# A change to a kernel

A Trainium2 kernel in raw Bass. Each change is traced through the code before it is run; then its result is given, and at the end why.

## The inputs

From the reference program:

~~~python
kernel_name = 'mk_flamingo_gated_d1_seqx_r2_279a30'
~~~

The reference program's inputs, by name, type and shape:

~~~text
x: float32 [8, 512, 512]
ctx_1024: float32 [8, 512, 512]
mask_SxS2_bk1: bool [512, 512]
g_xattn: float32 [1]
g_ffn: float32 [1]
L0_xattn_q_w: float32 [512, 512]
L0_xattn_q_b: float32 [512]
L0_xattn_k_w: float32 [512, 512]
L0_xattn_k_b: float32 [512]
L0_xattn_v_w: float32 [512, 512]
L0_xattn_v_b: float32 [512]
L0_xattn_o_w: float32 [512, 512]
L0_xattn_o_b: float32 [512]
L0_ffn_W_r: float32 [512, 512]
L0_ffn_W_k: float32 [512, 512]
L0_ffn_W_v: float32 [512, 512]
L0_ffn_mu_r: float32 [512]
L0_ffn_mu_k: float32 [512]
~~~

## The kernel

This version passes the check below. Parts that the changes do not touch are left out, as marked.

~~~python
from contextlib import ExitStack
import concourse.bass as bass
from concourse import mybir
F32 = mybir.dt.float32
F32R = mybir.dt.float32r
BF16 = mybir.dt.bfloat16
U8 = mybir.dt.uint8
I32 = mybir.dt.int32
ALU = mybir.AluOpType
ACT = mybir.ActivationFunctionType
P = 128
B, S, D = 8, 512, 512
NH, HD = 16, 32
CH = D // P
TT = S // P
GH = P // HD
GROUPS = NH // GH
TILES = GH * TT
EPS = 1e-5
SCALE = 1.0 / float(HD) ** 0.5
MASKED = 2.0 ** 100
RSQRT_MAGIC = float(0x5F3759DF)
NEWTON = 3
TERMS = 3
END = TILES + 1
def parts(kind, n, *steps):
    return {step: [(kind, n, part, len(steps))] for part, step in enumerate(steps)}
PE_SIDE = [
    parts("K", 2, *range(0, 6)) | parts("V", 1, *range(6, 12)) | parts("Q", 2, *range(12, 17)),
    parts("Q", 3, *range(0, 6)) | parts("K", 3, *range(6, 12)) | parts("V", 2, *range(12, 17)),
    parts("V", 3, *range(0, 6)) | parts("Q", 4, *range(6, 12)) | parts("K", 4, *range(12, 17)),
# ... lines 32 to 38 stand in the diff
    for c in range(GROUPS):
        for step, items in pe_side[c].items():
            for kind, n, part, of in items:
                if part == of - 1:
                    at = step + 1 + (lag if kind != "V" else 0)
                    table[c].setdefault(at if at < TILES else END, []).append((kind, n))
# ... lines 45 to 52 left out
            (then, 0, 14): ("spread", 0), (then, 1, 10): ("xT", 2), (then, 1, 12): ("xT", 3)}
def stats_at(nb):
    return ((0, 0, 1), (0, 0, 3), (0, 0, 5), (0, 0, 7)) if nb == 1 else (
        (nb - 2, 3, 7), (nb - 2, 3, 9), (nb - 1, 0, 3), (nb - 1, 0, 5))
# ... lines 57 to 63 stand in the diff
                      for pe_side in (PE_SIDE_FIRST, PE_SIDE))
PE_SIDES = [PE_SIDE_FIRST, PE_SIDE]
ORDER_LAST = [item for item in ORDER if item not in NEXT_BATCH]
ORDERS = [PROLOGUE, ORDER_FIRST] + [ORDER] * (B - 2) + [ORDER_LAST]
S_BANKS, SIDE_BANKS = 3, 2
SM_RING, P_RING = 4, 4
AHEAD_S, AHEAD_P = 3, 2
# ... lines 71 to 74 left out
UM = UNIT // P
# ... lines 76 to 80 left out
def build(nc, x, ctxT, mask, g_xattn, g_ffn, wq, bq, wk, bk, wv, bv, wo, bo, wr, wkk, wvv, mur, muk, ident_d, xT_d, out,
# ... lines 82 to 85 left out
    def sem(name):
        return keep.enter_context(nc.semaphore(name))
    def sb(stack, name, shape, dt=F32):
        return stack.enter_context(nc.sbuf_tensor(name, shape, dt))
    with keep:
# ... lines 91 to 102 left out
        mv2 = sb(keep, "mv2", [P, UM, 2])
        var_eps2 = sb(keep, "var_eps2", [P, UM])
        newton2 = sb(keep, "newton2", [P, UM])
        rstd2 = sb(keep, "rstd2", [P, UM])
# ... lines 107 to 110 left out
        x_rows = sb(stage1, "x_rows", [P, TT, D])
        cT_raw = sb(stage1, "cT_raw", [P, CH, S])
        qk_hi = [sb(stage1, f"{n}_hi", [P, S], F32R) for n in "qk"]
        qk_lo = [sb(stage1, f"{n}_lo", [P, S], F32R) for n in "qk"]
        stack = [[sb(stage1, f"{n}_stack{s}", [3 * HD, GH, S], F32R) for n in "qk"] for s in range(2)]
        v_sb = sb(stage1, "v_sb", [P, TT, D])
        pT = sb(stage1, "pT", [P, GH, TT, S])
        neg_s = sb(stage1, "neg_s", [P, SM_RING, S])
        probs = sb(stage1, "probs", [P, P_RING, S])
        mask_big = sb(stage1, "mask_big", [P, TT, S], BF16)
# ... lines 121 to 125 left out
        stats = sb(stage1, "stats", [P, TT, 6])
        mv = sb(stage1, "mv", [P, TT, 2])
        var_eps = sb(stage1, "var_eps", [P, TT])
        newton = sb(stage1, "newton", [P, TT])
        rstd = sb(stage1, "rstd", [P, TT])
        mean_rstd = sb(stage1, "mean_rstd", [P, 2, TT])
        rden_rows = [ctx_sb[0:TILES, s, 0:P] for s in range(2)]
        mask_u8 = probs[:].rearrange("p r k -> p (r k)").bitcast(U8)[:, 0:TT * S].rearrange("p (t k) -> p t k", t=TT)
# ... lines 134 to 159 left out
        small_ld, bias_ld, bv_ld = sem("small_ld"), sem("bias_ld"), sem("bv_ld")
        ident_ld = sem("ident_ld")
        mask_ld = sem("mask_ld")
        w_ld = [sem(f"w_ld{n}") for n in range(3)]
        consts = sem("consts")
        mask_done = sem("mask_done")
        w_hi_done, w_lo_done = sem("w_hi_done"), sem("w_lo_done")
        x_ld, c_ld = sem("x_ld"), sem("c_ld")
        rows_ld, xT_ld = [sem("rows_ld0"), sem("rows_ld1")], [sem("xT_ld0"), sem("xT_ld1")]
# ... lines 169 to 175 stand in the diff
        copied = [[sem(f"{n}_copied_head{j}") for j in range(GH)] for n in "qk"]
        rows1_ld = sem("rows1_ld")
        pv_mm = sem("pv_mm")
        s_mm, s_min, p_exp, p_tr = sem("s_mm"), sem("s_min"), sem("p_exp"), sem("p_tr")
        pt_out = [sem("pt_out_dve"), sem("pt_out_act")]
        rden_ready, rden_st, rden_ld, ctx_done = sem("rden_ready"), sem("rden_st"), sem("rden_ld"), sem("ctx_done")
        ctx_st = [sem("ctx_st0"), sem("ctx_st1")]
        w2_ld = [sem("w2_ld0"), sem("w2_ld1")]
        w2_hi_done, w2_lo_done = sem("w2_hi_done"), [sem(f"w2_lo_done{n}") for n in range(4)]
# ... lines 185 to 192 stand in the diff
        relu_done, kact_done, kacthi_done, kactlo_done, recept_done = (
            sem("relu_done"), sem("kact_done"), sem("kacthi_done"), sem("kactlo_done"), sem("recept_done"))
        y_done, o_done = sem("y_done"), sem("o_done")
        out_st = [sem("out_st0"), sem("out_st1")]
        def number(b, item, kinds):
            at = 0 if b is None else b + 1
            before = sum(len([i for i in order if i[0] in kinds]) for order in ORDERS[:at])
            return before + [i for i in ORDERS[at] if i[0] in kinds].index(item)
        def side_no(b, item):
            return number(b, item, "CTKQVR")
        def side_bank_of(b, item):
            if item in T_ITEMS:
# ... lines 205 to 207 left out
            return side_bank[side_no(b, item) % SIDE_BANKS]
# ... lines 209 to 212 left out
        def done(number):
            return number + 1 + SIDE_BANKS
# ... lines 215 to 220 left out
        def where(c, i):
            c, i = c + i // TILES, i % TILES
            return c % 2, i // TT, i % TT
        def blocks(bank):
            return bank[:].rearrange("p (a t) -> p a t", a=TT)
        CHAIN = 3 + 4 * NEWTON
        block = keep.enter_context(nc.Block())
        @block.sync
        def _(sp):
            def load_x(b):
                sp.dma_start(x_rows[:], x[bass.ds(b * S, S), :].rearrange("(t p) c -> p t c", p=P)).then_inc(x_ld, 16)
            def load_ctx(b):
                if b == 1:
                    sp.wait_ge(bn_done, 2 * TT)
# ... lines 235 to 254 left out
            def copy_rows(which, j, bands, source):
                for band in bands:
                    sp.dma_start(stack[0][which][HD * band:HD * (band + 1), j, :].bitcast(F32),
                                 source[which][HD * j:HD * (j + 1), :].bitcast(F32)).then_inc(copied[which][j], 16)
            sp.wait_ge(side_done, done(side_no(None, ("C", CH - 1))))
            sp.dma_start(cT_raw[:], x[bass.ds(S, S), :].rearrange("(p t) c -> p t c", t=TT)).then_inc(rows1_ld, 16)
            sp.wait_ge(side_done, done(side_no(None, ("K", 0))))
            for j in range(GH):
# ... lines 263 to 269 stand in the diff
                which = "QK".index(kind)
                g = n if b is None else b * GROUPS + n
                sp.wait_ge(side_hi, hi_no(b, (kind, n)) + 1)
                sp.dma_start(qk_dram[g, which, 0], qk_hi[which][:].bitcast(F32)).then_inc(part_st[which][0], 16)
                sp.wait_ge(side_done, done(side_no(b, (kind, n))))
                sp.dma_start(qk_dram[g, which, 1], qk_lo[which][:].bitcast(F32)).then_inc(part_st[which][1], 16)
            def load_bands(g, kind):
                which = "QK".index(kind)
                sp.wait_ge(s_mm, (g - 1) * TILES + HEAD)
                for part in range(2):
                    sp.wait_ge(part_st[which][part], g * 16)
                    for band in range(BANDS):
                        if ((0, 0, 1), (0, 1, 0))[which][band] == part:
                            sp.dma_start(stack[g % 2][which][HD * band:HD * (band + 1), :, :].bitcast(F32),
                                         qk_dram[g, which, part].rearrange("(j d) t -> d j t", j=GH)).then_inc(
# ... lines 285 to 298 left out
            def store_rden(b, c):
                sp.wait_ge(side_done, done(side_no(b, ("R", c))))
                sp.dma_start(rden_dram[b * GROUPS + c].rearrange("(r q) -> r q", r=TILES),
                             rden_rows[c % 2]).then_inc(rden_st, 16)
            def spread_rden(g):
                sp.wait_ge(rden_st, (g + 1) * 16)
                sp.wait_ge(ctx_done, g)
                for j in range(GH):
                    sp.dma_start(rden_bc[j * HD:(j + 1) * HD, :],
                                 rden_dram[g:g + 1, j * S:(j + 1) * S].to_broadcast([HD, S])).then_inc(rden_ld, 16)
            def batch(b):
                more = not is_last(b)
                for c in range(GROUPS):
                    g = b * GROUPS + c
                    previous = (b, c - 1) if c else (b - 1, GROUPS - 1)
                    if c == 0:
                        store(*((b - 1, "Q", 5) if b else (None, "Q", 1)))
                    if c == 1:
                        store(b, "Q", 2)
                    if c == 2 and not more:
                        load_w2(0)
                    if c == 3 and more:
                        store(b, "K", 4)
                    if g:
                        store_rden(*previous)
                    if c == 0 and b == 0:
                        load_bands(1, "Q")
                        store(0, "K", 1)
                        load_bands(1, "K")
# ... lines 328 to 335 left out
                    if c == 0:
                        store(b, "K", 2)
                    if c == 1:
                        store(b, "Q", 3)
# ... lines 340 to 343 left out
                    if c == 1:
                        store(b, "K", 3)
                    if c == 2 and more:
                        store(b, "Q", 4)
                    if c == 3 and more:
                        store(b, "K", 5)
                    if c == 2 and not more:
                        load_unit(0, 0)
                        sp.wait_ge(side_mm, mm_no(b, ("V", 3)) + 1)
# ... lines 353 to 380 left out
        def _(pe):
            def one_term(part, dst, w_hi, w_lo, r_hi, r_lo, lhs, rhs):
                left, right = ((w_hi, r_lo), (w_lo, r_hi), (w_hi, r_hi))[part]
                for a in range(CH):
                    mm = nc.tensor.matmul(dst, lhs(left, a), rhs(right, a), start=(part == 0 and a == 0),
                                          stop=(part == TERMS - 1 and a == CH - 1))
                return mm
            def three_terms(*operands):
                for part in range(TERMS):
                    mm = one_term(part, *operands)
                return mm
            def share(total, part, of):
                return range(total * part // of, total * (part + 1) // of)
            def side(b, kind, n, part, of):
                item = (kind, n)
# ... lines 396 to 405 stand in the diff
                    pe.wait_ge(ct_lo, b * CH + (share(CH * TERMS, part, of)[-1]) // TERMS + 1)
                if kind == "T":
                    pe.wait_ge(xhat_done, n + 1)
                    for a in range(CH):
                        mm = nc.tensor.transpose(bank[:, a * P:(a + 1) * P], x_rows[:, n, a * P:(a + 1) * P], ident[:])
                if kind in "QK":
                    which = "QK".index(kind)
# ... lines 413 to 418 stand in the diff
                if kind == "V":
                    for at in share(2 * TERMS * CH, part, of):
                        k, term, a = at // (TERMS * CH), at // CH % TERMS, at % CH
                        keys = 2 * (n % 2) + k
                        left, right = ((act_hi[1], w1_lo[2]), (act_lo[1], w1_hi[2]), (act_hi[1], w1_hi[2]))[term]
                        mm = nc.tensor.matmul(bank[:, k * UNIT:(k + 1) * UNIT], left[:, a, keys * P:(keys + 1) * P],
                                              right[:, a, n // 2 * UNIT:(n // 2 + 1) * UNIT],
                                              start=(term == 0 and a == 0), stop=(term == TERMS - 1 and a == CH - 1))
                if kind == "R":
                    pe.wait_ge(rden_ready, b * GROUPS + n + 1 + HEAD)
                    mm = nc.tensor.transpose(bank[0:TILES, 0:P], rden[:], ident[:])
                if part == of - 1:
                    mm.then_inc(side_mm, 1)
            def scores(b, c, i):
                slot, j, q = where(c, i)
                g = b * GROUPS + c + i // TILES
                if g == 0 and i % TT == 0:
                    for heads in copied:
                        pe.wait_ge(heads[j], BANDS * 16)
                if g and i % TILES == 0:
                    for bands in stacked:
                        pe.wait_ge(bands, g * BANDS * 16)
                pe.wait_ge(s_min, tile_no(b, c, i) + 1)
                nc.tensor.matmul(s_bank[tile_no(b, c, i) % S_BANKS][:], stack[slot][0][:, j, q * P:(q + 1) * P],
                                 stack[slot][1][:, j, :], start=True, stop=True).then_inc(s_mm, 1)
            def transpose_probs(b, c, i):
                pe.wait_ge(p_exp, tile_no(b, c, i) + 1 + SM_RING)
                pe.wait_ge(pt_out[i % 2], b * (GROUPS * TILES // 2) + (c * TILES + i) // 2 + HEAD)
                for a in range(TT):
# ... lines 448 to 450 left out
            def context(b, c):
# ... lines 452 to 454 left out
                for a in range(TT):
                    for j in range(GH):
                        head = c * GH + j
                        mm = nc.tensor.matmul(pv_bank[j * HD:(j + 1) * HD, :], v_sb[:, a, head * HD:(head + 1) * HD],
                                              pT[:, j, a, :], start=(a == 0), stop=(a == TT - 1))
# ... lines 460 to 471 stand in the diff
                    for i in range(TILES):
                        if i and not (is_last(b) and c == GROUPS - 1 and i + AHEAD_S >= TILES):
                            scores(b, c, i + AHEAD_S)
                        for item in listed(PE_SIDES, b, c, i):
                            side(b, *item)
# ... lines 477 to 479 left out
                    for item in listed(PE_SIDES, b, c, TILES):
                        side(b, *item)
                    if is_last(b) and c == GROUPS - 1:
                        transposes(0, 0)
                    else:
                        scores(b, c, TILES + AHEAD_S)
                    side(b, "R", c, 0, 1)
                    context(b, c)
            def first_o_proj(at):
                m, part = at // TERMS, at % TERMS
                if at == 0:
                    pe.wait_ge(w2_lo_done[0], 1)
                    pe.wait_ge(c2_lo, 1)
                    pe.wait_ge(side_done, done(side_no(B - 1, ("R", GROUPS - 2))))
                mm = one_term(part, o_bank[m][:], c_hi, c_lo, w2_hi[0], w2_lo[0],
                              lambda w, a: w[:, a, m * P:(m + 1) * P], lambda r, a: r[:, a, :])
                if part == TERMS - 1:
                    mm.then_inc(o_mm, 1)
            def transposes(b, h):
# ... lines 499 to 503 left out
                for m in range(UM):
                    pe.wait_ge(xh_done, u * UM + m + 1)
                    for a in range(CH):
                        mm = nc.tensor.transpose(k_bank[m][:, a * P:(a + 1) * P], xh[:, m, a * P:(a + 1) * P], ident[:])
                    mm.then_inc(t_mm, 1)
# ... lines 509 to 527 left out
            def r_proj(b, h):
# ... lines 529 to 532 left out
                if u == 0:
                    pe.wait_ge(side_done, done(side_no(B - 1, ("R", GROUPS - 1))))
# ... lines 535 to 560 left out
        def _(act):
# ... lines 562 to 564 left out
            def side(b, kind, n):
                item = (kind, n)
                bank = side_bank_of(b, item)
                if kind in "VR":
                    return
                g = n if b is None else b * GROUPS + n
                if kind in "QK" and g == 1:
                    for heads in copied["QK".index(kind)]:
                        act.wait_ge(heads, BANDS * 16)
                if kind in "QK" and g > 1:
                    for stored in part_st["QK".index(kind)]:
                        act.wait_ge(stored, (g - 1) * 16)
                if kind == "C":
                    if n == 0:
                        act.wait_ge(c_ld, 16)
                    nc.scalar.copy(act_hi[1][:, n, :], cT_raw[:, n, :]).then_inc(side_hi, 1)
                    return
                act.wait_ge(side_mm, mm_no(b, item) + 1)
                if kind == "T":
                    nc.scalar.copy(act_hi[0][:, :, n * P:(n + 1) * P], blocks(bank)).then_inc(side_hi, 1)
                if kind in "QK":
                    which = "QK".index(kind)
                    bias = (bq_neg, bk_col)[which][:, n % 4:n % 4 + 1]
                    nc.scalar.activation(qk_hi[which][:], bank[:], ACT.Identity, bias=bias).then_inc(side_hi, 1)
            def load_rows(b, t):
                act.wait_ge(x_lo, (b - 1) * CH)
                if t >= 2:
                    act.wait_ge(bn_done, b * TT + t - 1)
                act.dma_start(x_rows[:, t % 2, :],
                              x[bass.ds(b * S, S), :].rearrange("(p t) c -> t p c", t=TT)[t]).then_inc(rows_ld[t % 2], 16)
            def load_xT(b, a):
                if b == 1:
                    act.wait_ge(side_done, done(side_no(None, ("T", TT - 1))))
                if b > 1 or a >= 2:
                    act.wait_ge(x_lo, (b - 1) * CH + (a - 1 if a >= 2 else 0))
# ... lines 600 to 606 stand in the diff
                act.dma_start(x_rows[:, 0:2, :].rearrange("p k t -> p (k t)"),
                              mr_dram[b:b + 1, :].to_broadcast([P, 2 * S])).then_inc(mr_ld, 16)
            def prepare(b, c, i):
                for nb in (b + 1, b + 2):
# ... lines 611 to 627 left out
                nc.scalar.activation(probs[:, i % P_RING, :], neg_s[:, i % SM_RING, :], ACT.Exp,
                                     bias=negmax[:, k:k + 1], scale=-1.0,
                                     accum_out=den[:, g, k:k + 1]).then_inc(p_exp, 1)
            def probs_out(b, c, i):
# ... lines 632 to 637 stand in the diff
                    act.wait_ge(bias_ld, 16 * 2)
                    nc.scalar.mul(bq_neg[:], bq_col[:], -SCALE).then_inc(consts, 1)
                    split_w(0)
                    split_w(2)
# ... lines 642 to 656 stand in the diff
                    probs_out(b, c, i)
            def batch(b):
                for c in range(GROUPS):
                    for i in range(TILES):
# ... lines 661 to 666 left out
                    for kind, n in listed(HI_SIDE, b, c, END):
                        side(b, kind, n)
# ... lines 669 to 684 left out
            def xT_out(b, h):
                u = b * 2 + h
                if h == 1:
                    act.wait_ge(xT_done, u * UM)
                    nc.scalar.copy(xT[:, 1, :, 0:1], xT[:, 0, :, UNIT:UNIT + 1]).then_inc(carry_done, 1)
                for m in range(UM):
                    act.wait_ge(t_mm, u * UM + m + 1)
                    nc.scalar.copy(xT[:, h, :, 1 + m * P:1 + (m + 1) * P], blocks(k_bank[m])).then_inc(xT_done, 1)
# ... lines 693 to 723 left out
        def _(dve):
            def split_w(n):
                dve.wait_ge(w_hi_done, 1 + (1, 0, 2).index(n))
                nc.vector.scalar_tensor_tensor(out=w1_lo[n][:], in0=pT[:, n], scalar=-SCALE if n == 0 else 1.0,
                                               in1=w1_hi[n][:], op0=ALU.mult, op1=ALU.subtract).then_inc(w_lo_done, 1)
            def row_stats(b, t):
                if b == 0:
                    dve.wait_ge(x_ld, 16)
                    rows = x_rows[:, t, :]
                elif b == 1:
                    dve.wait_ge(rows1_ld, 16)
                    rows = cT_raw[:, t, :]
                else:
                    dve.wait_ge(rows_ld[t % 2], ((b - 2) * 2 + t // 2 + 1) * 16)
                    rows = x_rows[:, t % 2, :]
                dve.wait_ge(mv_done, b * TT)
# ... lines 740 to 746 stand in the diff
                    nc.vector.bn_aggr(mv[:, t, :], stats[:, t, :]).then_inc(mv_done, 1)
            def side(b, kind, n):
                item = (kind, n)
                bank = side_bank_of(b, item)
                if kind == "V":
                    dve.wait_ge(side_mm, mm_no(b, item) + 1)
                    cols = slice(n // 2 * UNIT, (n // 2 + 1) * UNIT)
                    nc.vector.tensor_tensor(v_sb[:, 2 * (n % 2):2 * (n % 2) + 2, cols],
                                            bank[:].rearrange("p (k e) -> p k e", k=2),
                                            bv_row[:, None, cols].to_broadcast([P, 2, UNIT]), ALU.add).then_inc(side_done, 1)
                    return
                if kind == "R":
                    dve.wait_ge(side_mm, mm_no(b, item) + 1)
                    dve.wait_ge(ctx_st[n % 2], (b * 2 + n // 2) * 16 + DMA_HEAD)
                    nc.vector.tensor_copy(rden_rows[n % 2], bank[0:TILES, 0:P]).then_inc(side_done, 1)
                    return
                dve.wait_ge(side_hi, hi_no(b, item) + 1)
                if kind == "C":
                    nc.vector.tensor_tensor(act_lo[1][:, n, :], cT_raw[:, n, :], act_hi[1][:, n, :],
                                            ALU.subtract).then_inc(side_done, 1)
                if kind == "T":
                    t = slice(n * P, (n + 1) * P)
                    nc.vector.tensor_tensor(act_lo[0][:, :, t], blocks(bank), act_hi[0][:, :, t],
                                            ALU.subtract).then_inc(side_done, 1)
                if kind in "QK":
                    which = "QK".index(kind)
                    bias = (bq_neg, bk_col)[which][:, n % 4:n % 4 + 1]
                    nc.vector.scalar_tensor_tensor(out=qk_lo[which][:], in0=bank[:], scalar=bias, in1=qk_hi[which][:],
                                                   op0=ALU.add, op1=ALU.subtract).then_inc(side_done, 1)
            def divide(b, c):
                g = b * GROUPS + c
                dve.wait_ge(rden_ld, (g + 1) * GH * 16)
                dve.wait_ge(pv_mm, g + 1)
                nc.vector.tensor_tensor(ctx_sb[:, c % 2, :], pv_bank[:], rden_bc[:], ALU.mult).then_inc(ctx_done, 1)
            def mask_and_min(b, c, i):
                _, _, q = where(c, i)
                k = i % TILES
                dve.wait_ge(s_mm, tile_no(b, c, i) + 1 + HEAD)
                dve.wait_ge(p_exp, tile_no(b, c, i) + 1)
                nc.vector.tensor_tensor_reduce(neg_s[:, i % SM_RING, :], s_bank[tile_no(b, c, i) % S_BANKS][:], mask_big[:, q, :], 1.0,
                                               3e38, ALU.add, ALU.min, negmax[:, k:k + 1]).then_inc(s_min, 1)
            def probs_out(b, c, i):
                _, j, q = where(c, i)
                dve.wait_ge(p_tr, tile_no(b, c, i) + 1 + P_RING)
                nc.vector.tensor_copy(pT[:, j, :, q * P:(q + 1) * P], blocks(pt_bank[i % 2])).then_inc(pt_out[0], 1)
            def reciprocals(b, c):
# ... lines 793 to 813 stand in the diff
                side(None, kind, n)
                if (kind, n) == ("Q", 0):
# ... lines 816 to 827 stand in the diff
                    probs_out(b, c, i)
            def batch(b):
                for c in range(GROUPS):
                    for i in range(TILES):
# ... lines 832 to 847 left out
                    if is_last(b) and c == GROUPS - 2:
                        dve.wait_ge(w2_hi_done, 1)
                        nc.vector.tensor_tensor(w2_lo[0][:], w2_raw[:, 0], w2_hi[0][:],
                                                ALU.subtract).then_inc(w2_lo_done[0], 1)
                    if is_last(b) and c == GROUPS - 1:
                        context_lo(0, 1)
                    for kind, n in listed(LO_SIDE, b, c, END):
                        side(b, kind, n)
                    if not (is_last(b) and c == GROUPS - 1):
                        side(b, "R", c)
            def context_lo(b, h):
                dve.wait_ge(c2_hi, b * 2 + h + 1)
                nc.vector.tensor_tensor(c_lo[:], c_raw[:, h], c_hi[:], ALU.subtract).then_inc(c2_lo, 1)
            def residual1(b, h):
# ... lines 862 to 867 left out
                for m in range(UM):
                    dve.wait_ge(o_mm, u * UM + m + 1)
                    nc.vector.scalar_tensor_tensor(out=x1[:, h, m], in0=o_bank[m][:], scalar=tg[:, 0:1],
                                                   in1=x_in[:, h, m], op0=ALU.mult, op1=ALU.add).then_inc(x1_done, 1)
                dve.wait_ge(mv2_done, u * UM)
                dve.wait_ge(xh_done, u * UM)
                for m in range(UM):
                    dve.wait_ge(x1_done, u * UM + m + 1)
                    nc.vector.bn_stats(stats2[:, m, :], x1[:, h, m]).then_inc(bn2_done, 1)
                for m in range(UM):
                    dve.wait_ge(bn2_done, u * UM + m + 1)
# ... lines 879 to 885 stand in the diff
                                            ALU.subtract, ALU.mult).then_inc(xh_done, 1)
            for b in range(B):
                batch(b)
            def difference(b, h):
                u = b * 2 + h
                dve.wait_ge(xT_done, (u + 1) * UM)
                if h == 1:
                    dve.wait_ge(carry_done, b + 1)
                dve.wait_ge(mix_done[1], u * CH)
                nc.vector.tensor_tensor(diff[:], xT[:, h, :, 1:1 + UNIT], xT[:, h, :, 0:UNIT],
                                        ALU.subtract).then_inc(diff_done, 1)
                dve.wait_ge(diff_done, u + 1)
            def mixed(b, h, n):
                dve.wait_ge(mixlo_done[n], b * 2 + h)
                for a in range(CH):
                    nc.vector.scalar_tensor_tensor(out=mix[n][:, a], in0=diff[:, a],
                                                   scalar=(muk_col, mur_col)[n][:, a:a + 1],
                                                   in1=xT[:, h, a, 0:UNIT], op0=ALU.mult,
                                                   op1=ALU.add).then_inc(mix_done[n], 1)
            def mixed_lo(b, h, n):
                dve.wait_ge(mixhi_done[n], b * 2 + h + 1)
                nc.vector.tensor_tensor(mix_lo[n][:], mix[n][:], mix_hi[n][:], ALU.subtract).then_inc(mixlo_done[n], 1)
            def step2(b, h):
# ... lines 909 to 917 left out
                for m in range(UM):
                    dve.wait_ge(relu_done, u * UM + m + 1)
                    nc.vector.scalar_tensor_tensor(out=kact[:, m], in0=k_bank[m][:], scalar=0.0, in1=relu[:, m],
                                                   op0=ALU.max, op1=ALU.mult).then_inc(kact_done, 1)
                dve.wait_ge(kacthi_done, u + 1)
                nc.vector.tensor_tensor(kact_lo[:].rearrange("p a t -> p (a t)"), kact[:].rearrange("p m d -> p (m d)"),
                                        kact_hi[:].rearrange("p a t -> p (a t)"), ALU.subtract).then_inc(kactlo_done, 1)
# ... lines 925 to 934 left out
                for m in range(UM):
                    dve.wait_ge(v_mm, u * UM + m + 1)
                    dve.wait_ge(recept_done, u * UM + m + 1 + HEAD)
                    nc.vector.scalar_tensor_tensor(out=o_sb[:, h, m], in0=v_bank[m][:], scalar=tg[:, 1:2],
                                                   in1=recept[:, m], op0=ALU.mult, op1=ALU.mult).then_inc(y_done, 1)
# ... lines 940 to 943 left out
            side(B - 1, "R", GROUPS - 1)
# ... lines 945 to 950 left out
        def _(pool):
            for ring, length in ((side_done, SIDE_BANKS), (s_min, S_BANKS), (p_exp, SM_RING), (p_tr, P_RING)):
                pool.sem_inc(ring, length)
            for signal in (s_mm, *pt_out, rden_ready, kact_done, y_done, recept_done, kactlo_done, o_done):
                pool.sem_inc(signal, HEAD)
            for signal in (*ctx_st, *out_st):
                pool.sem_inc(signal, DMA_HEAD)
            def inverse_root(base, sem_, var, ve, y, t):
                n = [0]
                def link(ins):
                    n[0] += 1
                    ins.then_inc(sem_, 1)
                    pool.wait_ge(sem_, base + n[0])
                link(nc.gpsimd.tensor_scalar(ve, var, EPS, None, ALU.add))
                link(nc.gpsimd.tensor_scalar(t.bitcast(I32), ve.bitcast(I32), -0.5, RSQRT_MAGIC, ALU.mult, ALU.add))
                link(nc.gpsimd.tensor_copy(y, t))
                for _ in range(NEWTON):
                    link(nc.gpsimd.tensor_tensor(t, y, y, ALU.mult))
                    link(nc.gpsimd.tensor_tensor(t, t, ve, ALU.mult))
                    link(nc.gpsimd.tensor_scalar(t, t, -0.5, 1.5, ALU.mult, ALU.add))
# ... lines 971 to 980 stand in the diff
                nc.gpsimd.tensor_tensor(x_rows[:, 2 + a % 2, :], x_rows[:, 2 + a % 2, :], x_rows[:, 0, :],
                                        ALU.subtract).then_inc(x_mid, 1)
            def scale_rows(b, a):
                pool.wait_ge(x_mid, (b - 1) * CH + a + 1)
                nc.gpsimd.tensor_tensor(x_rows[:, 2 + a % 2, :], x_rows[:, 2 + a % 2, :], x_rows[:, 1, :],
                                        ALU.mult).then_inc(x_hat, 1)
            def x_rounded(b, a):
                pool.wait_ge(x_hat, (b - 1) * CH + a + 1)
                pool.wait_ge(side_mm, mm_no(b - 1, ("Q", GROUPS - 1)) + 1)
                nc.gpsimd.tensor_copy(act_hi[0][:, a, :], x_rows[:, 2 + a % 2, :]).then_inc(x_hi, 1)
            def x_rest(b, a):
                pool.wait_ge(x_hi, (b - 1) * CH + a + 1)
                nc.gpsimd.tensor_tensor(act_lo[0][:, a, :], x_rows[:, 2 + a % 2, :], act_hi[0][:, a, :],
                                        ALU.subtract).then_inc(x_lo, 1)
            def c_rounded(b, a):
                pool.wait_ge(c_ld, b * 16 + 16)
                pool.wait_ge(side_mm, mm_no(b - 1, ("V", 3)) + 1)
                nc.gpsimd.tensor_copy(act_hi[1][:, a, :], cT_raw[:, a, :]).then_inc(ct_hi, 1)
            def c_rest(b, a):
# ... lines 1000 to 1006 stand in the diff
                    for a in pair:
                        centre(b, a)
                    for a in pair:
# ... lines 1010 to 1019 left out
            def add_bias(b, h):
                pool.wait_ge(x2_ld[h], b * 16 + 16)
                nc.gpsimd.tensor_tensor(x_in[:, h], x_in[:, h], tgbo[:, None, :].to_broadcast([P, UM, D]),
                                        ALU.add).then_inc(xb_done, 1)
# ... lines 1024 to 1030 stand in the diff
                    inverse_root2(*((b, 1) if h == 0 else (b + 1, 0)))
                if not is_last(b):
                    add_bias(b + 1, h)
                pool.wait_ge(y_done, (u + 1) * UM + HEAD)
                nc.gpsimd.tensor_tensor(o_sb[:, h], o_sb[:, h], x1[:, h], ALU.add).then_inc(o_done, 1)
            def split_w2(n):
                pool.wait_ge(w2_hi_done, n + 1)
                nc.gpsimd.tensor_tensor(w2_lo[n][:], w2_raw[:, n % 2], w2_hi[n][:], ALU.subtract).then_inc(w2_lo_done[n], 1)
# ... lines 1039 to 1048 left out
def kernel(x, ctx_1024, mask_SxS2_bk1, g_xattn, g_ffn, L0_xattn_q_w, L0_xattn_q_b, L0_xattn_k_w, L0_xattn_k_b,
# ... lines 1050 to 1054 left out
    def turned(w):
        return np.ascontiguousarray(np.asarray(w).T)
    def columns(v):
        return np.ascontiguousarray(np.asarray(v).reshape(CH, P).T)
# ... lines 1059 to 1085 left out
~~~

## The check

Each version is built for the chip and then run in the instruction-level simulator with its race detector on. The run must end, and the outputs must be finite and agree with the reference within bounds. A version can fail by a data race, a semaphore race, a deadlock, NaN or inf, wrong values, a read of memory that it has not written, or a refusal by the build. The simulator fills memory that was never written with NaN and refuses most reads of bytes that still belong to an earlier tile.

## Change 1, to the kernel above

~~~diff
--- before.py
+++ after.py
@@ -32,7 +32,7 @@
     parts("V", 0, *range(0, 6)) | parts("K", 5, *range(6, 12)) | parts("Q", 5, *range(12, 17)),
 ]
 PE_SIDE_FIRST = [
-    parts("K", 1, *range(0, 4)) | parts("K", 2, *range(4, 8)) | parts("V", 1, *range(8, 12)) | parts("Q", 2, *range(12, 17)),
+    parts("K", 1, *range(0, 5)) | parts("K", 2, *range(5, 9)) | parts("V", 1, *range(9, 13)) | parts("Q", 2, *range(13, 17)),
 ] + PE_SIDE[1:]
 def out_side(pe_side, lag):
     table = [{} for _ in range(GROUPS)]
@@ -57,7 +57,8 @@
 DIVIDE_STEP = 12
 HI_SIDE, LO_SIDE = ([out_side(pe_side, lag) for pe_side in (PE_SIDE_FIRST, PE_SIDE)] for lag in (0, 1))
 C_ITEMS, T_ITEMS = [("C", n) for n in range(CH)], [("T", n) for n in range(TT)]
-PROLOGUE = C_ITEMS + [("K", 0)] + T_ITEMS + [("Q", 0), ("V", 0), ("Q", 1)]
+PROLOGUE = C_ITEMS + T_ITEMS + [("K", 0), ("Q", 0), ("V", 0), ("Q", 1)]
+QUERIES1 = (0, 0, 3)
 NEXT_BATCH = [("Q", 4), ("K", 4), ("V", 0), ("Q", 5), ("K", 5)]
 ORDER_FIRST, ORDER = ([item for c in range(GROUPS) for item in
                        [i[:2] for step in range(END) for i in pe_side[c].get(step, []) if i[2] == 0] + [("R", c)]]
@@ -169,7 +170,7 @@
         mr_copy, mr_st, mr_ld = sem("mr_copy"), sem("mr_st"), sem("mr_ld")
         x_mid, x_hat, x_hi, x_lo = sem("x_mid"), sem("x_hat"), sem("x_hi"), sem("x_lo")
         ct_hi, ct_lo = sem("ct_hi"), sem("ct_lo")
-        bn_done, mv_done, pool_chain, xhat_done = sem("bn_done"), sem("mv_done"), sem("pool_chain"), sem("xhat_done")
+        bn_done, mv_done, root_chain, xhat_done = sem("bn_done"), sem("mv_done"), sem("root_chain"), sem("xhat_done")
         side_mm, side_hi, side_done = sem("side_mm"), sem("side_hi"), sem("side_done")
         part_st = [[sem(f"{n}_{part}_st") for part in ("hi", "lo")] for n in "qk"]
         stacked = [sem(f"{n}_stacked") for n in "qk"]
@@ -185,8 +186,8 @@
         c2_ld, x2_ld = [sem("c2_ld0"), sem("c2_ld1")], [sem("x2_ld0"), sem("x2_ld1")]
         c2_hi, c2_lo, xb_done = sem("c2_hi"), sem("c2_lo"), sem("xb_done")
         o_mm, x1_done, bn2_done, mv2_done = sem("o_mm"), sem("x1_done"), sem("bn2_done"), sem("mv2_done")
-        pool_chain2, xh_done, t_mm, xT_done, carry_done = (
-            sem("pool_chain2"), sem("xh_done"), sem("t_mm"), sem("xT_done"), sem("carry_done"))
+        root_chain2, xh_done, t_mm, xT_done, carry_done = (
+            sem("root_chain2"), sem("xh_done"), sem("t_mm"), sem("xT_done"), sem("carry_done"))
         diff_done, mix_done, mixhi_done, mixlo_done = sem("diff_done"), [sem("mixk"), sem("mixr")], [
             sem("mixk_hi"), sem("mixr_hi")], [sem("mixk_lo"), sem("mixr_lo")]
         k_mm, r_mm, v_mm = sem("k_mm"), sem("r_mm"), sem("v_mm")
@@ -263,7 +264,7 @@
                 copy_rows(1, j, (0, 2), qk_hi)
                 copy_rows(1, j, (1,), qk_lo)
             sp.wait_ge(side_done, done(side_no(None, ("Q", 0))))
-            for j in range(GH):
+            for j in range(2, GH):
                 copy_rows(0, j, (0, 1), qk_hi)
                 copy_rows(0, j, (2,), qk_lo)
             def store(b, kind, n):
@@ -396,10 +397,10 @@
                 bank = side_bank_of(b, item)
                 if kind == "C":
                     return
-                if part == 0 and kind != "T":
+                if part == 0 and kind != "T" and not (b is None and kind == "K"):
                     pe.wait_ge(side_done, side_no(b, item) + 1)
-                if part == 0 and b is None and n == 0 and kind in "QK":
-                    pe.wait_ge(side_done, done(side_no(None, ("T", TT - 1) if kind == "Q" else ("C", CH - 1))))
+                if part == 0 and b is None and (kind, n) == ("Q", 0):
+                    pe.wait_ge(side_done, done(side_no(None, ("T", TT - 1))))
                 if (kind, n) == ("Q", 4):
                     pe.wait_ge(x_lo, b * CH + (share(CH * TERMS, part, of)[-1]) // TERMS + 1)
                 if (kind, n) == ("K", 4):
@@ -413,6 +414,8 @@
                     cols = slice((n % 4) * P, (n % 4 + 1) * P)
                     w_hi, w_lo, r_hi, r_lo = w1_hi[which], w1_lo[which], act_hi[which], act_lo[which]
                     for at in share(TERMS * CH, part, of):
+                        if b is None and kind == "K" and at % TERMS == 0:
+                            pe.wait_ge(side_done, done(side_no(None, ("C", at // TERMS))))
                         left, right = ((w_hi, r_lo), (w_lo, r_hi), (w_hi, r_hi))[at % TERMS]
                         mm = nc.tensor.matmul(bank[:], left[:, at // TERMS, cols], right[:, at // TERMS, :],
                                               start=(at == 0), stop=(at == TERMS * CH - 1))
@@ -460,12 +463,11 @@
                 mm.then_inc(pv_mm, 1)
             pe.wait_ge(ident_ld, 16)
             for kind, n in PROLOGUE:
-                if (kind, n) == ("Q", 1):
-                    for i in range(AHEAD_S):
-                        scores(0, 0, i)
                 if kind in "KQV":
                     pe.wait_ge(w_lo_done, 1 + "KQV".index(kind))
                 side(None, kind, n, 0, 1)
+            for i in range(AHEAD_S):
+                scores(0, 0, i)
             scores(0, 0, AHEAD_S)
             def batch(b):
                 for c in range(GROUPS):
@@ -600,7 +602,7 @@
                 act.dma_start(x_rows[:, 2 + a % 2, :], xT_d[bass.ds(b * D + a * P, P), :]).then_inc(xT_ld[a % 2], 16)
             def store_mean_rstd(b):
                 act.wait_ge(mr_copy, b)
-                act.wait_ge(pool_chain, (b + 1) * CHAIN)
+                act.wait_ge(root_chain, (b + 1) * CHAIN)
                 act.dma_start(mr_dram[b].rearrange("(k p t) -> p k t", k=2, p=P), mean_rstd[:]).then_inc(mr_st, 16)
             def spread_mean_rstd(b):
                 act.wait_ge(mr_st, b * 16)
@@ -632,6 +634,10 @@
                 _, j, q = where(c, i)
                 act.wait_ge(p_tr, tile_no(b, c, i) + 1 + P_RING)
                 nc.scalar.copy(pT[:, j, :, q * P:(q + 1) * P], blocks(pt_bank[i % 2])).then_inc(pt_out[1], 1)
+            def copy_queries(j):
+                for band, source in enumerate((qk_hi, qk_hi, qk_lo)):
+                    act.dma_start(stack[0][0][HD * band:HD * (band + 1), j, :].bitcast(F32),
+                                  source[0][HD * j:HD * (j + 1), :].bitcast(F32)).then_inc(copied[0][j], 16)
             split_w(1)
             for kind, n in PROLOGUE:
                 if kind == "K":
@@ -642,15 +648,21 @@
                 if (kind, n) == ("Q", 1):
                     for i in range(AHEAD_P):
                         exp(0, 0, i)
+                    continue
                 if (kind, n) == ("Q", 0):
                     act.wait_ge(consts, 1)
                 side(None, kind, n)
                 if (kind, n) == ("Q", 0):
+                    act.wait_ge(side_done, done(side_no(None, ("Q", 0))))
+                    for j in range(2):
+                        copy_queries(j)
                     act.wait_ge(small_ld, 16 * 5)
                     nc.scalar.activation(tg[:], gates[:], ACT.Tanh).then_inc(consts, 1)
             def tile_step(b, c, i):
                 if not (is_last(b) and c == GROUPS - 1 and i + AHEAD_P >= TILES):
                     exp(b, c, i + AHEAD_P)
+                if (b, c, i) == QUERIES1:
+                    side(None, "Q", 1)
                 for kind, n in listed(HI_SIDE, b, c, i):
                     side(b, kind, n)
                 if i % 2:
@@ -740,7 +752,7 @@
                 nc.vector.bn_stats(stats[:, t, :], rows).then_inc(bn_done, 1)
             def mean_and_variance(b):
                 if b:
-                    dve.wait_ge(pool_chain, b * CHAIN)
+                    dve.wait_ge(root_chain, b * CHAIN)
                     dve.wait_ge(mr_copy, b - 1)
                 for t in range(TT):
                     dve.wait_ge(bn_done, b * TT + t + 1)
@@ -793,21 +805,39 @@
                 g = b * GROUPS + c
                 dve.wait_ge(p_exp, (g + 1) * TILES + SM_RING)
                 nc.vector.reciprocal(rden[:], den[:, c % 2, :]).then_inc(rden_ready, 1)
+            def inverse_root0():
+                n = [0]
+                def link(ins):
+                    n[0] += 1
+                    ins.then_inc(root_chain, 1)
+                    dve.wait_ge(root_chain, n[0])
+                ve, y, t = var_eps[:], rstd[:], newton[:]
+                link(nc.vector.tensor_scalar(ve, mv[:, :, 1], EPS, None, ALU.add))
+                link(nc.vector.tensor_scalar(t.bitcast(I32), ve.bitcast(I32), -0.5, RSQRT_MAGIC, ALU.mult, ALU.add))
+                link(nc.vector.tensor_copy(y, t))
+                for _ in range(NEWTON):
+                    link(nc.vector.tensor_tensor(t, y, y, ALU.mult))
+                    link(nc.vector.tensor_tensor(t, t, ve, ALU.mult))
+                    link(nc.vector.tensor_scalar(t, t, -0.5, 1.5, ALU.mult, ALU.add))
+                    link(nc.vector.tensor_tensor(y, y, t, ALU.mult))
             for t in range(TT):
                 row_stats(0, t)
             mean_and_variance(0)
+            dve.wait_ge(mv_done, TT)
+            inverse_root0()
+            dve.wait_ge(root_chain, CHAIN)
+            for t in range(TT):
+                nc.vector.tensor_scalar(x_rows[:, t, :], x_rows[:, t, :], mv[:, t, 0:1], rstd[:, t:t + 1],
+                                        ALU.subtract, ALU.mult).then_inc(xhat_done, 1)
             split_w(1)
             for kind, n in PROLOGUE:
                 if kind == "K":
-                    dve.wait_ge(pool_chain, CHAIN)
-                    for t in range(TT):
-                        nc.vector.tensor_scalar(x_rows[:, t, :], x_rows[:, t, :], mv[:, t, 0:1], rstd[:, t:t + 1],
-                                                ALU.subtract, ALU.mult).then_inc(xhat_done, 1)
                     split_w(0)
                 if (kind, n) == ("Q", 1):
                     dve.wait_ge(mask_done, 1)
-                    for i in range(AHEAD_S - 1):
+                    for i in range(AHEAD_S):
                         mask_and_min(0, 0, i)
+                    continue
                 if (kind, n) == ("Q", 0):
                     split_w(2)
                     dve.wait_ge(consts, 1)
@@ -816,12 +846,13 @@
                     dve.wait_ge(mask_ld, 16)
                     nc.vector.tensor_scalar(mask_big[:], mask_u8, MASKED, None, ALU.mult).then_inc(mask_done, 1)
                     dve.wait_ge(bv_ld, 16)
-            mask_and_min(0, 0, AHEAD_S - 1)
             dve.wait_ge(consts, 2)
             nc.vector.tensor_scalar(tgbo[:], tgbo[:], tg[:, 0:1], None, ALU.mult).then_inc(consts, 1)
             def tile_step(b, c, i):
                 if not (is_last(b) and c == GROUPS - 1 and i + AHEAD_S >= TILES):
                     mask_and_min(b, c, i + AHEAD_S)
+                if (b, c, i) == QUERIES1:
+                    side(None, "Q", 1)
                 for kind, n in listed(LO_SIDE, b, c, i):
                     side(b, kind, n)
                 if i % 2 == 0:
@@ -879,7 +910,7 @@
                     nc.vector.bn_aggr(mv2[:, m, :], stats2[:, m, :]).then_inc(mv2_done, 1)
             def normalise2(b, h):
                 u = b * 2 + h
-                dve.wait_ge(pool_chain2, (u + 1) * CHAIN)
+                dve.wait_ge(root_chain2, (u + 1) * CHAIN)
                 dve.wait_ge(t_mm, u * UM)
                 for m in range(UM):
                     nc.vector.tensor_scalar(xh[:, m], x1[:, h, m], mv2[:, m, 0:1], rstd2[:, m:m + 1],
@@ -971,10 +1002,10 @@
                     link(nc.gpsimd.tensor_tensor(y, y, t, ALU.mult))
             def rstd_of(b):
                 pool.wait_ge(mv_done, (b + 1) * TT)
-                if b:
-                    pool.wait_ge(mr_st, (b - 1) * 16)
-                    nc.gpsimd.tensor_copy(mean_rstd[:, 0, :], mv[:, :, 0]).then_inc(mr_copy, 1)
-                inverse_root(b * CHAIN, pool_chain, mv[:, :, 1], var_eps[:], mean_rstd[:, 1, :] if b else rstd[:], newton[:])
+                pool.wait_ge(root_chain, b * CHAIN)
+                pool.wait_ge(mr_st, (b - 1) * 16)
+                nc.gpsimd.tensor_copy(mean_rstd[:, 0, :], mv[:, :, 0]).then_inc(mr_copy, 1)
+                inverse_root(b * CHAIN, root_chain, mv[:, :, 1], var_eps[:], mean_rstd[:, 1, :], newton[:])
             def centre(b, a):
                 pool.wait_ge(xT_ld[a % 2], ((b - 1) * 2 + a // 2 + 1) * 16)
                 pool.wait_ge(mr_ld, b * 16)
@@ -1000,7 +1031,6 @@
                 pool.wait_ge(ct_hi, (b - 1) * CH + a + 1)
                 nc.gpsimd.tensor_tensor(act_lo[1][:, a, :], cT_raw[:, a, :], act_hi[1][:, a, :],
                                         ALU.subtract).then_inc(ct_lo, 1)
-            rstd_of(0)
             for b in range(1, B):
                 rstd_of(b)
                 for pair in ((0, 1), (2, 3)):
@@ -1024,7 +1054,7 @@
             def inverse_root2(b, h):
                 u = b * 2 + h
                 pool.wait_ge(mv2_done, (u + 1) * UM)
-                inverse_root(u * CHAIN, pool_chain2, mv2[:, :, 1], var_eps2[:], rstd2[:], newton2[:])
+                inverse_root(u * CHAIN, root_chain2, mv2[:, :, 1], var_eps2[:], rstd2[:], newton2[:])
             def step2(b, h):
                 u = b * 2 + h
                 if not (h and is_last(b)):
~~~

### Trace

1. Hunks in order.
- `PE_SIDE_FIRST[0]`: K1 moves to steps 0-4, K2 to 5-8, V1 to 9-12, Q2 to 13-16.
- `PROLOGUE`: T items go before K0; `QUERIES1 = (0, 0, 3)` is new.
- `pool_chain`/`pool_chain2` become `root_chain`/`root_chain2`, with their waits.
- SP copies only query heads 2 and 3; ACT's `copy_queries` does heads 0 and 1 (`stack[0][0]`, `copied[0][j]`).
- PE: K0 loses its bank wait and gains one wait per context chunk; the first scores follow Q1's matmuls.
- ACT and DVE: evacuation of Q1 moves into `tile_step` (0,0,3).
- DVE: `inverse_root0` replaces Pool's `rstd_of(0)`, and the x-hat ops come earlier; the third `mask_and_min` joins the loop.
- Pool: `rstd_of` loses its b = 0 branch.

2. Numbering. `side_no` now gives C 0-3, T 4-7, K0 8, Q0 9, V0 10, Q1 11, K1 12, K2 13, V1 14, Q2 15. `done(n)` is n+3, since Pool seeds 2. DVE finishes C, T, K0, Q0, V0, then Q1 at step 3, then K1. K1's last part is step 4, so HI is at 5 and LO at 6. ACT's order is also C, T, K0, Q0, Q1, K1. Both agree with the item order, and PE's issue order T, K0, Q0, V0, Q1, K1 does too. The bodies of `mm_no` and `hi_no` are left out, but the order they would number is unbroken.

3. Can K0 overwrite a live bank without its wait? K0 had number 4 and now has 8: `side_bank[8 % 2]` is bank 0 either way. C items use no bank. The T banks stand in left-out lines 205-207. In the old order K0's matmuls preceded T's, and T had no bank wait, so a T in bank 0 would have overwritten K0 before its evacuation and the old version would not pass. From the old version's pass, T does not share K0's bank. Q0 is bank 1 as before, and `done(side_no(None, ("T", TT - 1)))` = 10 still precedes it.

4. K0's operands: at chunk a, `at % TERMS == 0` falls at 0, 3, 6, 9, with waits 3, 4, 5, 6. DVE increments for C0 only after `side_hi`, so both `act_hi[1][:, a]` and `act_lo[1][:, a]` are written. Would DVE increments before Pool's two satisfy 3 too soon? Three DVE increments include C0, so the data still exist. V0 needs all chunks; PE has already waited for 6.

5. Other bank waits: V0 waits 11, which is K0 done. Q1 waits 12, Q0 done. K1 at step 0 waits 13, V0 done. K2 at step 5 waits 14, Q1 done. V1 at 9 waits 15, K1 done at DVE step 6. Q2 at 13 waits 16, K2 done at DVE step 10.

6. Does K2's wait form a cycle with Q1's late evacuation? PE reaches step 5 after scores 8, which needs `s_min` 9, hence mask of tile 5, done at DVE step 2. DVE step 3 needs scores 6, issued at PE step 3, then Q1's `side_hi`. ACT step 3 runs `exp` for tile 5, whose minimum is from DVE step 2, then `side(None, "Q", 1)`. Its `side_mm` was posted in the prologue and its `copied` waits depend on DMAs already issued. PE step 5 is needed by none of these, so the chain runs forward.

7. Prologue progress. DVE does statistics, root and x-hat, then `split_w(1)`, which ACT feeds first. PE's T0 needs `xhat_done` 1, available without PE. ACT and DVE take C then T; at K, ACT runs `split_w(0)` and `split_w(2)`, and DVE `split_w(0)`. K0 needs `w_lo_done` 1, Q0 needs 2, V0 needs 3, and DVE's `split_w(2)` precedes its Q0 evacuation. At Q0 ACT waits `done(Q0)` = 12; DVE needs `w_hi_done` 3, `consts` 1 and ACT's own `side_hi`, already issued. DVE's later `consts` 2 comes from ACT's tanh after the DMA issues. No circle.

8. First scores: PE runs Q1, then tiles 0-2 and 3. DVE masks 0-2 in the prologue and 3 at step 0; tile 3 needs `s_min` 4, mask 0. ACT's prologue exps 0 and 1 need those masks. Mask 3 needs `p_exp` 4, the seed; mask 4 needs exp 0. The moved third mask has the same waits.

9. Query copies: bands 0 and 1 take `qk_hi`, band 2 `qk_lo`, three DMAs of 16 per head. Head 0 and 1 are solely ACT's, 2 and 3 solely SP's, so each semaphore reaches `BANDS * 16` once; BANDS' definition is left out but three bands cover 96 rows of `[3 * HD, GH, S]`. Reads follow `side_done` 12, which follows ACT's `qk_hi` write and DVE's `qk_lo` write. The Trainium skill's DMA page warns that only the full count shows landed data; scores wait for full `copied[.][j]`. For j = 1 that wait recurs at tile 4 by `i % TT == 0`.

10. Could Q1 overwrite `qk_hi[0]` while copies read it? ACT side for g = 1 waits all four heads of `copied[0]`; DVE's `qk_lo[0]` write follows through `side_hi`. SP's `store(None, "Q", 1)` then waits both signals. Q2 on ACT waits `part_st[0]` 16, and K2 waits `part_st[1]` 16 from `store(0, "K", 1)`; SP reaches that after the Q1 store and `load_bands(1, "Q")`, none of which needs K2. K1 on ACT waits the K copies from SP.

11. `inverse_root0`. `dve.wait_ge(mv_done, TT)` precedes the first link, and every link waits its own count, which satisfies the Trainium skill's VectorE warning that a same-engine read-after-write needs a semaphore. Links: 3 + 4*3 = 15 = CHAIN. `rstd` is written by the copy and the Newton products, and the x-hat ops read it after 15. `ve`, `y` and `t` are SBUF fp32 [P, 4]; the int32 view with mult and add computes in fp32 inside VectorE, like the estimate Pool made. In-place x-hat follows `bn_done`, waited in `mean_and_variance`.

12. Two engines now increment `root_chain`. Pool's first increment stands behind `pool.wait_ge(root_chain, b * CHAIN)` with b = 1, thus 15, when DVE has finished all of its increments and waits up to 15. Pool's values 16 to 30 could reach no DVE link wait ahead of time. `var_eps` and `newton` pass to Pool by the same wait. `mean_and_variance(1)` waits 15 and `mr_copy` 0, then overwrites `mv`; are x-hat reads of `mv` complete? PE's T items waited all four `xhat_done`, and tiles on DVE follow T3's evacuation, so they are. ACT's `store_mean_rstd(1)` waits 30, Pool's last link.

13. Removed `b` branch: for b = 1 `mr_st` wait is 0 and `mean_rstd` has no earlier user. `rstd` is not touched by Pool any more. SP's refill of `cT_raw` waits C3's `done` = 6; it may now overlap T and K0, but neither reads `cT_raw`.

14. Aliases: `mask_u8` lies in `probs`; DVE converts it at Q0, before any mask whose `s_min` ACT's exp awaits. `pT` holds raw weights; PE waits `w_lo_done` 3 before V0, hence before any transposed probabilities reach `pT`.

15. Weighing: no cycle, uncovered read or unordered write is found. The riskiest new access is Q1's late overwrite of `qk_hi[0]` beside ACT-issued copies, closed by `act.wait_ge(heads, BANDS * 16)`; next is the shared `root_chain`, closed by Pool's wait for 15. The left-out T bank lines leave a small remainder. The forecast is a pass.

Verdict before the run: it passes the check (chance of passing: 85 in 100).

### Result

The version failed with a semaphore race.

~~~text
SemaphoreRace: PE (I-1173) waits for semaphore $133 side_done >= 3, which can be met by Pool (I-16563) (incremented it to 2), DVE (I-13010) (incremented it to 3) and also by DVE (I-13010) (incremented it to 3), DVE (I-13012) (incremented it to 4), DVE (I-13014) (incremented it to 5), DVE (I-13016) (incremented it to 6), DVE (I-13018) (incremented it to 7), DVE (I-13020) (incremented it to 8), DVE (I-13022) (incremented it to 9): on hardware the wait may pass after either.
~~~

## Trying a fix

PE's new chunk wait in K0 asks for `side_done >= 3`, meant as Pool's seed of 2 plus C0. DVE has seven increments listed, 3 to 9: C0-C3 and T0-T2. Any three reach 3 without Pool's. Step 4 raises this and looks only at data, but the uncounted increments must also follow Pool's, and nothing orders them. Moving `rstd_of(0)` to `inverse_root0` removed DVE's wait for `pool_chain` `CHAIN`, which had placed x-hat and T behind all seeds; the C increments had never been behind them, and C0-C2 alone can meet the new wait for 3. SP's wait for 6 after C3 has the same slip. `s_mm`, seeded later than `s_min`, likely does too, depending on the unprinted `HEAD`. A repair can order DVE behind every seed before its first `side_done` increment; waiting on the last one, `out_st[1]`, covers all.

~~~diff
--- before.py
+++ after.py
@@ -821,4 +821,5 @@
                     link(nc.vector.tensor_scalar(t, t, -0.5, 1.5, ALU.mult, ALU.add))
                     link(nc.vector.tensor_tensor(y, y, t, ALU.mult))
+            dve.wait_ge(out_st[1], DMA_HEAD)
             for t in range(TT):
                 row_stats(0, t)
~~~

Pool's seeds are its first instructions and wait for nothing, so the new wait cannot deadlock. Output stores that also raise `out_st[1]` depend on DVE's results and come after it. Every DVE increment of `side_done` now follows Pool's 2, so extra ones are harmless for 3 to 6; x-hat carries the order to PE before scores. The risk is another fault hidden behind this one, such as the unprinted T banks against K0. A pass is likely. Chance of passing: 84 in 100.

The patched version passed the check.

The run confirms that ordering DVE behind Pool's seeds lets every printed wait on `side_done` pass; the patched version was not run on a chip. It cures the fault and keeps the change. It gives up only an overlap: `row_stats` and `mean_and_variance` need no seed, yet now wait. That the output stores follow DVE's results, and that `s_mm` was exposed, rest on left-out lines, and no run tested either alone.

## Why change 1 failed

The message decides the rule: an increment that a wait did not count, where it can help to meet the wait in place of one that it counted, must be ordered after the wait or after all the increments that it counted, Pool's seed among them. In the passing kernel only the four C increments preceded DVE's wait for `CHAIN`, and four cannot meet a wait for 6. A chip is not shown harmed: a value v implies at least v - 2 DVE increments, so 3 always includes C0.

The trace in hindsight. Step 4 asked the right question, "Would DVE increments before Pool's two satisfy 3 too soon?", and closed it with "Three DVE increments include C0, so the data still exist." The data argument is sound, but it assumed that safe data ends the matter.

Step 13 treated the removed Pool branch as a matter of `mr_st`, `mean_rstd` and `rstd` only. It did not list the removed `dve.wait_ge(pool_chain, CHAIN)` as the edge that put the seeds before DVE's later increments. It also took SP's wait for 6 as C3's `done` without asking whether six of DVE's increments could now meet it before Pool's. The deleted wait, the Pool seeding loop and the new wait for 3 are all printed, so the failure could be found.

Step 15 looked for a cycle, an uncovered read or an unordered write, and so passed over an unordered increment.

To carry over. When a change removes a wait for an engine that also seeds a counting semaphore, check whether the seed is still ordered before the other engine's increments. For each wait, count whether those of the increments that are not ordered after the wait can reach the value without the seed, even when the data would be safe.
